# A change to a kernel

A Trainium2 kernel in raw Bass. Each change is traced through the code before it is run; then its result is given, and at the end why.

## The inputs

From the reference program:

~~~python
kernel_name = 'mk_decoder_postln_d1_seqx_r4_68b6b9'
~~~

The reference program's inputs, by name, type and shape:

~~~text
x: float32 [16, 112, 256]
ctx_1024: float32 [16, 375, 256]
L0_attn_ln0_w: float32 [256]
L0_attn_ln0_b: float32 [256]
L0_attn_ln1_w: float32 [4, 256]
L0_attn_ln1_b: float32 [4, 256]
L0_attn_ln2_w: float32 [4, 256]
L0_attn_ln2_b: float32 [4, 256]
L0_attn_time_decay: float32 [4, 256]
L0_attn_time_first: float32 [4, 256]
L0_attn_tmk: float32 [4, 256]
L0_attn_tmv: float32 [4, 256]
L0_attn_tmr: float32 [4, 256]
L0_attn_Wk: float32 [4, 256, 256]
L0_attn_Wv: float32 [4, 256, 256]
L0_attn_Wr: float32 [4, 256, 256]
L0_attn_Wo: float32 [4, 256, 256]
L0_attn_cmk: float32 [4, 256]
L0_attn_cmr: float32 [4, 256]
L0_attn_Wck: float32 [4, 1024, 256]
L0_attn_Wcv: float32 [4, 256, 1024]
L0_attn_Wcr: float32 [4, 256, 256]
L0_xattn_Wq: float32 [256, 256]
L0_xattn_bq: float32 [256]
L0_xattn_Wk: float32 [256, 256]
L0_xattn_bk: float32 [256]
L0_xattn_Wv: float32 [256, 256]
L0_xattn_bv: float32 [256]
L0_xattn_Wp: float32 [256, 256]
L0_xattn_bp: float32 [256]
L0_ffn_w_router: float32 [256, 8]
L0_ffn_w_gating: float32 [256, 8]
L0_ffn_w_gate: float32 [8, 256, 1024]
L0_ffn_w_up: float32 [8, 256, 1024]
L0_ffn_w_down: float32 [8, 1024, 256]
~~~

## The kernel

This version passes the check below. Parts that the changes do not touch are left out, as marked.

~~~python
from contextlib import ExitStack
import concourse.bass as bass
from concourse import mybir
from concourse.alu_op_type import AluOpType as ALU
FP32 = mybir.dt.float32
F32R = mybir.dt.float32r
ACT = mybir.ActivationFunctionType
AX = mybir.AxisListType
P = 128
B, T, C = 16, 112, 256
L, F = 4, 1024
CB = C // P
G = 4
GROUPS = B // G
STEPS = L * GROUPS
T1 = T + 1
EPS = 1e-5
NEVER = -1e38
MOST = 24.0
UNIT = -0.5 / C
# ... lines 21 to 25 left out
S = 375
STILES = 3
ST = S // STILES
CG = 2
H, D = 16, 16
E = 8
FB = F // P // 2
WH = 2 * CB * FB * P + FB * C
GATE_TEMP = 0.1
N = B * T
TILES = N // P
# ... lines 37 to 63 left out
def rwkv_phase(nc, g, io):
    ctx = ExitStack()
    with ctx:
        def sb(name, shape, dt=FP32):
            return ctx.enter_context(nc.sbuf_tensor(name, shape, dt))
        def sem(name):
            return ctx.enter_context(nc.semaphore(name))
        x = g["x"]
        ident = g["ident"]
# ... lines 73 to 79 left out
        eps, most = sb("eps", [P, 1]), sb("most", [P, 1])
        xn = {1: sb("xn1", [T, G, C]), 2: sb("xn2", [T, G, C])}
        st = {k: sb(f"st{k}", [T, G // 2, 6]) for k in (0, 1, 2)}
        moments = {k: st[k][:].rearrange("p i (e n) -> p (i e) n", n=3) for k in (0, 1, 2)}
        mean = {k: moments[k][:, :, 1] for k in (0, 1, 2)}
        m2 = {k: moments[k][:, :, 2] for k in (0, 1, 2)}
        lnv = {k: sb(f"lnv{k}", [T, G]) for k in (0, 1, 2)}
        y0 = {k: sb(f"y0{k}", [T, G]) for k in (0, 1, 2)}
        yy = {k: sb(f"yy{k}", [T, G]) for k in (0, 1, 2)}
        rstd = {k: sb(f"rstd{k}", [T, G]) for k in (0, 1, 2)}
        shift = sb("shift", [T, G])
# ... lines 91 to 103 left out
        lnden, rec = e2b[:, :, :, 1:T1], e1b[:, :, :, 1:T1]
# ... lines 105 to 110 left out
        pair = [ctx.enter_context(nc.psum_tensor(f"pair{i}", [P, 2, 512], FP32)) for i in range(4)]
# ... lines 112 to 114 left out
        w_in = {n: sem("w_in_" + n) for n in ("k", "v", "r", "o", "cr", "cv")}
        stage_in, whi_ready, wlo_ready = sem("stage_in"), sem("whi_ready"), sem("wlo_ready")
        const_set = sem("const_set")
        lnstat = {k: sem(f"lnstat{k}") for k in (0, 1, 2)}
        lnlog = {k: sem(f"lnlog{k}") for k in (0, 1, 2)}
        lny0 = {k: sem(f"lny0{k}") for k in (0, 1, 2)}
# ... lines 121 to 123 left out
        shift_ready = sem("shift_ready")
# ... lines 125 to 127 left out
        arg_ready, side_ready, exp_ready = sem("arg_ready"), sem("side_ready"), sem("exp_ready")
# ... lines 129 to 137 left out
        HIDDEN = (1, 0, 2, 1)
# ... lines 139 to 191 left out
            def did(ins):
                ins.then_inc(dve_step, 1)
                steps[0] += 1
                return steps[0]
            def after(n):
                dve.wait_ge(dve_step, n)
            def chunk(m):
                c = m % GROUPS
                return x[:, c * G:(c + 1) * G, :]
# ... lines 201 to 206 left out
            def rsqrt(k, m):
                dve.wait_ge(lny0[k], m + 1)
                after(did(dve.tensor_tensor(yy[k][:], y0[k][:], y0[k][:], ALU.mult)))
                after(did(dve.scalar_tensor_tensor(yy[k][:], m2[k], C * EPS, yy[k][:], ALU.add, ALU.mult)))
                after(did(dve.scalar_tensor_tensor(rstd[k][:], yy[k][:], -3.0 * C, y0[k][:], ALU.add, ALU.mult)))
            def normalise(k, out, xc, done=None):
                for i in range(G):
                    last = dve.tensor_scalar(out[:, i, :], xc[:, i, :], mean[k][:, i:i + 1], rstd[k][:, i:i + 1],
                                             ALU.subtract, ALU.mult)
                    if i < G - 1 or done is None:
                        n = did(last)
                if done is not None:
                    last.then_inc(done, 1)
                return n
# ... lines 221 to 394 left out
        def _(act):
# ... lines 396 to 416 left out
            def out(m, which, dst, done, func=ACT.Copy, scale=1.0):
                act.wait_ge(kvr_done, 3 * m + which + 1)
                act.activation(dst, pair[KVR[which]][:, :, 0:G * T].rearrange("p b (g t) -> p b g t", t=T), func,
                               scale=scale).then_inc(done, 1)
# ... lines 421 to 462 left out
            def gate(m):
# ... lines 464 to 466 left out
                act.activation(cth[:], pair[3][0:T].rearrange("p i (g c) -> p (i g) c", c=C), ACT.Tanh,
                               scale=0.5).then_inc(cth_ready, 1)
# ... lines 469 to 527 left out
        def _(pe):
            pe.wait_ge(const_set, 12)
            def turn(k, m, banks):
                pe.wait_ge(xn_ready[k], m + 1)
                for b in range(CB):
                    for i in range(G):
                        ins = pe.transpose(banks[:, b, i * T:(i + 1) * T], xn[k][:, i, b * P:(b + 1) * P],
                                           ident[0:T, 0:T])
                    ins.then_inc(turned[k], 1)
# ... lines 537 to 545 left out
            def tokens_out(banks, src, w, ready, count, waits):
                for i in range(G):
                    for b in range(CB):
                        if i == 0 and b < waits:
                            pe.wait_ge(ready, count + b + 1)
                        ins = pe.matmul(banks[0:T, i // 2, (i % 2) * C:(i % 2 + 1) * C], src[:, b, i, :], w[:, b, :],
                                        start=b == 0, stop=b == CB - 1)
                return ins
            def hidden(m, j):
                banks = pair[HIDDEN[j]]
# ... lines 556 to 584 left out
            for s in range(-3, STEPS + 1):
                m = s
                if valid(m):
                    pe.wait_ge(w_in["o"], 16 * (m // GROUPS + 1))
# ... lines 589 to 592 left out
                    tokens_out(pair[0], rw[m % 2], wo, wkv_ready, m, 1).then_inc(wo_done, 1)
                m = s - 1
                if valid(m):
                    pe.wait_ge(wlo_ready, 2 * (m // GROUPS) + 2)
                    pe.wait_ge(w_in["cv"], 16 * (m // GROUPS + 1))
# ... lines 598 to 622 left out
                if valid(m):
                    pe.wait_ge(w_in["cr"], 16 * (m // GROUPS + 1))
                    if m:
                        pe.wait_ge(cq_done, 2 * m)
                    tokens_out(pair[3], mixed["cr"], wcr, mix2_ready, 4 * m, CB).then_inc(cr_done, 1)
# ... lines 628 to 638 left out
                    pe.wait_ge(relu_done, 4 * m + 1)
                    hidden(m, 3)
def attention_phase(nc, g, io):
    ctx = ExitStack()
    with ctx:
        def sb(name, shape, dt=FP32):
            return ctx.enter_context(nc.sbuf_tensor(name, shape, dt))
# ... lines 646 to 693 stand in the diff
            i, c = n % G, n // G
            return i, (c if c < GROUPS else None), (c - 1 if c else None)
# ... lines 696 to 701 stand in the diff
                pool.memset(v[i][:, :, :, P:P + 1], 1.0).then_inc(const_set, 1)
            m = mask[:].rearrange("p (a b) -> p a b", b=D)
            pool.wait_ge(mask_set, 1)
            pool.affine_select(out=m, in_=m, compare_op=ALU.is_ge, fill=0.0, base=0, pattern=[[-D, P // D], [0, D]],
                               channel_multiplier=1).then_inc(mask_set, 1)
            pool.wait_ge(mask_set, 2)
            pool.affine_select(out=m, in_=m, compare_op=ALU.is_ge, fill=0.0, base=D - 1,
                               pattern=[[D, P // D], [0, D]], channel_multiplier=-1).then_inc(mask_set, 1)
        @block.sync
        def _(sp):
# ... lines 712 to 724 stand in the diff
            load_half(sp, g["raw"][0], io, 0, 0, g["raw_in"][0])
            for j in range(2, B // CG):
                sp.wait_ge(proj_done, CG * (j - 1))
                load_context(sp, io, ct, ct_in, j)
                if j * CG % G == 0 and j * CG // G >= 2:
                    c = j * CG // G
                    sp.wait_ge(sum_done, c - 1)
                    load_x(c)
            for c in range(GROUPS):
                sp.wait_ge(x2_ready, c + 1)
                sp.dma_start(io["x2"].rearrange("(s t) c -> t s c", t=T)[:, c * G:(c + 1) * G, :],
                             x[:, c * G:(c + 1) * G, :]).then_inc(g["x2_kept"], 16)
        @block.vector
        def _(dve):
            steps = [0]
            def did(ins):
                ins.then_inc(dve_step, 1)
                steps[0] += 1
                return steps[0]
            def after(n):
                dve.wait_ge(dve_step, n)
            def chunk(c):
# ... lines 747 to 846 stand in the diff
                dve.wait_ge(g["x2t_ready"], c + 1)
                after(did(dve.tensor_copy(g["xh"][:, :, cols], g["x2t"][:, :, cols])))
                dve.tensor_tensor(g["xl"][:, :, cols], g["x2t"][:, :, cols], g["xh"][:, :, cols], ALU.subtract)\
                    .then_inc(g["xl_ready"], 1)
            def low_weights(j):
# ... lines 852 to 867 stand in the diff
                    add_input(c1)
                if i == 2 and c1 is not None:
                    q_normalise(c1)
                if i == 3 and c2 is not None:
                    add_attention(c2)
# ... lines 873 to 885 stand in the diff
        @block.scalar
        def _(act):
            def v_out(s):
                act.wait_ge(proj_done, s + 1)
                if s >= 2:
# ... lines 891 to 914 stand in the diff
                    .then_inc(g["x2t_ready"], 1)
            def high_weights(j):
                if j == 0:
# ... lines 918 to 929 stand in the diff
                if i == 0 and c1 is not None:
                    rsqrt0(1, c1)
                if i == 3 and c2 is not None:
                    rsqrt0(2, c2)
                if i == 3 and c1 is not None:
                    act.wait_ge(q_turned, CB * (c1 + 1))
                    act.activation(qt[c1 % 2][:], qbanks[:, :, 0:G * T], ACT.Copy).then_inc(qt_ready, 1)
                if n + 1 < B:
# ... lines 938 to 949 stand in the diff
            act.wait_ge(g["r_done"], 1)
# ... lines 951 to 1025 stand in the diff
                        pe.wait_ge(g["x2t_ready"], c)
# ... lines 1027 to 1033 stand in the diff
            route(pe, kvp, g, EARLY)
def expert_phase(nc, g, io):
    ctx = ExitStack()
    with ctx:
        def sb(name, shape, dt=FP32):
            return ctx.enter_context(nc.sbuf_tensor(name, shape, dt))
        def sem(name):
            return ctx.enter_context(nc.semaphore(name))
        x, ident, raw, raw_in, x2_kept = g["x"], g["ident"], g["raw"], g["raw_in"], g["x2_kept"]
        eps = sb("eps4", [P, 1])
        xh, xl, xt, logit, acc = g["xh"], g["xl"], g["x2t"], g["logit"], g["acc"]
# ... lines 1045 to 1053 stand in the diff
        st, mv = sb("fst", [P, TILES, 6]), sb("fmv", [P, TILES, 2])
        lnv, y0, yy, rstd, shift = (sb(n, [P, TILES]) for n in ("flnv", "fy0", "fyy", "frstd", "fshift"))
        turned = ctx.enter_context(nc.psum_tensor("fbanks01", [P, 2, 512], FP32))
        bank = [turned[:, 0], turned[:, 1]]
        bank += [ctx.enter_context(nc.psum_tensor(f"fbank{i}", [P, 512], FP32)) for i in range(2, 8)]
        eps_set, xk_in = sem("feps_set"), sem("xk_in")
        x_turned, xt_ready, xl_ready, logit_ready = g["x2_turned"], g["x2t_ready"], g["xl_ready"], g["logit_ready"]
        larg_ready, lexp_ready, cw_ready = sem("larg_ready"), sem("lexp_ready"), sem("cw_ready")
# ... lines 1062 to 1065 left out
        lnstat, lnlog, lny0, shift_ready, out_ready, out_stored = (sem(n) for n in (
# ... lines 1067 to 1075 left out
        def tiles(c):
            return range(c * COLS // P, min((c + 1) * COLS, N) // P)
# ... lines 1078 to 1093 left out
        def _(pool):
            pool.memset(eps[:], EPS).then_inc(eps_set, 1)
        @block.sync
        def _(sp):
            load_half(sp, raw[1], io, 0, 1, raw_in[1])
            with sp.Fori(1, E) as e:
                for h in range(2):
                    sp.wait_ge(wh_ready, SPLIT_E * e - SPLIT_E + 3 * h + 3)
                    sp.wait_ge(wl_ready, SPLIT_E * e - SPLIT_E + 3 * h + 3)
                    load_half(sp, raw[h], io, e, h, raw_in[h])
            sp.wait_ge(x2_kept, 16 * GROUPS)
            sp.dma_start(xk[:], io["x2"].rearrange("(k p) c -> p k c", p=P)).then_inc(xk_in, 16)
            for c in range(GROUPS):
                k = slice(tiles(c).start, tiles(c).stop)
                sp.wait_ge(out_ready, c + 1)
                sp.dma_start(io["out"].rearrange("b t c -> (b t) c").rearrange("(k p) c -> p k c", p=P)[:, k, :],
                             acc[:, k, :]).then_inc(out_stored, 16)
            sp.wait_ge(out_stored, 16 * GROUPS)
        @block.vector
        def _(dve):
            steps = [0]
            def did(ins):
                ins.then_inc(dve_step, 1)
                steps[0] += 1
                return steps[0]
            def after(n):
                dve.wait_ge(dve_step, n)
            def split_x(c):
                cols = slice(c * G * T, (c + 1) * G * T)
                dve.wait_ge(xt_ready, c + 1)
                after(did(dve.tensor_copy(xh[:, :, cols], xt[:, :, cols])))
                dve.tensor_tensor(xl[:, :, cols], xt[:, :, cols], xh[:, :, cols], ALU.subtract).then_inc(xl_ready, 1)
            def low_weights(e, h, j):
                reached(dve, wh_ready, e * SPLIT_E + 3 * h + j + 1)
                reached(dve, down_done, e * DOWN_E + downs(h * GROUPS - GROUPS))
                dve.tensor_tensor(part(wl[h], j), part(raw[h], j), part(wh[h], j), ALU.subtract).then_inc(wl_ready, 1)
            def combine_weights():
                lf = logit[:].rearrange("p w k e -> p (w k) e")
                ct = cw[:].rearrange("p e k -> p k e")
# ... lines 1133 to 1162 left out
            def accumulate(e, t, start):
                for i, k in enumerate(tiles(t % GROUPS)):
                    if i % 2 == 0:
                        dve.wait_ge(down_done, e * DOWN_E + downs(t) + i // 2 + 1)
                    ps = bank[4 + 2 * (t % 2) + i // 2][:, (i % 2) * C:(i % 2 + 1) * C]
# ... lines 1168 to 1190 left out
            def final_stats(c):
                k = tiles(c)
                xc = xk[:, k.start:k.stop, :]
# ... lines 1194 to 1196 left out
                for i in k:
                    last = did(dve.bn_stats(st[:, i, :], xk[:, i, :]))
                after(last)
                for i in k:
                    last = dve.bn_aggr(mv[:, i, :], st[:, i, :])
# ... lines 1202 to 1227 left out
        def _(act):
# ... lines 1229 to 1265 left out
            def rsqrt0(c):
# ... lines 1267 to 1269 left out
                act.wait_ge(lnlog, c + 1)
                act.activation(y0[:, k], lnv[:, k], ACT.Exp, scale=-0.5).then_inc(lny0, 1)
            def final_norm(c):
                act.wait_ge(shift_ready, c + 1)
                for k in tiles(c):
                    ins = act.activation(acc[:, k, :], xk[:, k, :], ACT.Identity, bias=shift[:, k:k + 1],
                                         scale=rstd[:, k:k + 1])
# ... lines 1277 to 1333 left out
def build(nc, io):
    with ExitStack() as ctx:
        g = {
            "x": ctx.enter_context(nc.sbuf_tensor("x", [T, B, C], FP32)),
            "ident": ctx.enter_context(nc.sbuf_tensor("ident", [P, P], FP32)),
            "raw": [ctx.enter_context(nc.sbuf_tensor(f"raw{i}", [P, WH], FP32)) for i in range(2)],
            "ct_in": [ctx.enter_context(nc.semaphore(f"ct_in{i}")) for i in range(2)],
            "wkv_in": ctx.enter_context(nc.semaphore("wkv_in")),
            "raw_in": [ctx.enter_context(nc.semaphore(f"raw_in{i}")) for i in range(2)],
            "x2_kept": ctx.enter_context(nc.semaphore("x2_kept")),
        }
        for n in ("x2_turned", "x2t_ready", "xl_ready", "wh_ready", "wl_ready", "wrt_in", "r_done", "logit_ready"):
            g[n] = ctx.enter_context(nc.semaphore(n))
        g["stage"] = g["raw"][0][:, 0:CB * F]
        cols = CB * CG * S
# ... lines 1349 to 1351 left out
        g["xh"], g["xl"] = (ctx.enter_context(nc.sbuf_tensor(n, [P, CB, N], F32R)) for n in ("xh", "xl"))
        g["wh"], g["wl"] = ([ctx.enter_context(nc.sbuf_tensor(n, [P, WH], F32R))] for n in ("wh0", "wl0"))
        g["acc"] = ctx.enter_context(nc.sbuf_tensor("acc", [P, TILES, C], FP32))
        g["x2t"] = g["acc"][:].rearrange("p k c -> p (k c)").rearrange("p (b n) -> p b n", b=CB)
        g["wrt"] = ctx.enter_context(nc.sbuf_tensor("wrt", [P, CB, 2 * E], FP32))
        g["logit"] = ctx.enter_context(nc.sbuf_tensor("logit", [P, 2, TILES, E], FP32))
        attention_phase(nc, g, io)
        expert_phase(nc, g, io)
def lay_out(inputs):
    import numpy as np
    def rows(w):
        *lead, k, n = w.shape
        return np.ascontiguousarray(np.moveaxis(w.reshape(*lead, k // P, P, n), -3, -2))
    a = {k.removeprefix("L0_"): np.asarray(v) for k, v in inputs.items()}
    out = {"x": a["x"], "ln0_w": a["attn_ln0_w"], "ln0_b": a["attn_ln0_b"]}
    for n, name in (("k", "Wk"), ("v", "Wv"), ("r", "Wr"), ("o", "Wo"), ("ck", "Wck"), ("cr", "Wcr"), ("cv", "Wcv")):
        out["w_" + n] = rows(np.swapaxes(a["attn_" + name], -1, -2))
    prm = [a["attn_" + n] for n in ("ln1_w", "ln1_b", "tmk", "tmv", "tmr", "time_decay", "time_first", "ln2_w",
                                    "ln2_b", "cmk", "cmr")]
    out["prm"] = np.ascontiguousarray(np.stack(prm).reshape(len(prm), L, CB, P).transpose(3, 1, 2, 0))
# ... lines 1372 to 1379 stand in the diff
    return out
def kernel(**inputs):
    import concourse.bacc as bacc
    from concourse.bass_utils import run_bass_kernel_spmd
    nc = bacc.Bacc("TRN2", target_bir_lowering=False, num_devices=1)
    arrays = lay_out(inputs)
    io = {n: nc.dram_tensor(f"in_{n}", a.shape, mybir.dt.from_np(a.dtype), kind="ExternalInput").ap()
          for n, a in arrays.items()}
    io["x2"] = nc.dram_tensor("x2_kept", (N, C), FP32, kind="Internal").ap()
    io["out"] = nc.dram_tensor("out_x", (B, T, C), FP32, kind="ExternalOutput").ap()
    build(nc, io)
    r = run_bass_kernel_spmd(nc, [{f"in_{n}": a for n, a in arrays.items()}], core_ids=[0])
    return r.results[0]["out_x"]
~~~

## The check

Each version is built for the chip and then run in the instruction-level simulator with its race detector on. The run must end, and the outputs must be finite and agree with the reference within bounds. A version can fail by a data race, a semaphore race, a deadlock, NaN or inf, wrong values, a read of memory that it has not written, or a refusal by the build. The simulator fills memory that was never written with NaN and refuses most reads of bytes that still belong to an earlier tile.

## Change 1, to the kernel above

~~~diff
--- before.py
+++ after.py
@@ -646,48 +646,54 @@
         def sem(name):
             return ctx.enter_context(nc.semaphore(name))
         x, ident = g["x"], g["ident"]
-        wkv, bk, bv = g["wkv"], sb("bk", [ST, C]), sb("bv", [P, C])
-        mask = sb("mask", [P, P])
-        bvm = sb("bvm", [P, CB, P])
+        wkv, mask = g["wkv"], sb("mask", [P, P])
+        ones, onesr = sb("ones", [2, P]), sb("onesr", [2, P], F32R)
+        rows, rowm = sb("rows", [2, 3, C]), sb("rowm", [2, 3, C])
+        rowh, rowl, bias = (sb(n, [2, 3, C], F32R) for n in ("rowh", "rowl", "bias"))
+        bv = sb("bv", [P, CB, 2])
         ct = g["ct"] + [sb("ct1", [P, CB, CG * S])[:]]
         k = [sb(f"k{i}", [ST, STILES, C]) for i in range(2)]
         v = [sb(f"v{i}", [ST, STILES, CB, P + 1]) for i in range(2)]
         top, total, rec = (sb(n, [ST, STILES * H]) for n in ("top", "total", "rec"))
-        kc = sb("kc", [P, CB])
-        kvm = sb("kvm", [P, CB, P])
-        kvbd, kcbd = (sb(n, [P, 2 * G, CB, P]) for n in ("kvbd", "kcbd"))
+        kvbd = sb("kvbd", [P, 2 * G, CB, P])
+        kcm = sb("kcm", [P, 2 * G, CB, P // D])
         wq, wp = sb("wq", [P, CB, C]), sb("wp", [P, CB, C])
-        bq, bp = sb("bq", [T, C]), sb("bp", [T, C])
         eps = sb("eps3", [P, 1])
         xin = [sb(f"xin{i}", [T, G, C]) for i in range(2)]
-        st, mv = ({i: sb(f"{n}{i}", [T, G, w]) for i in (1, 2)} for n, w in (("ast", 6), ("amv", 2)))
-        lnv, y0, yy, rstd = ({i: sb(f"{n}{i}", [T, G]) for i in (1, 2)} for n in ("alnv", "ay0", "ayy", "arstd"))
+        st = {i: sb(f"ast{i}", [T, G // 2, 6]) for i in (1, 2)}
+        moments = {i: st[i][:].rearrange("p i (e n) -> p (i e) n", n=3) for i in (1, 2)}
+        mean = {i: moments[i][:, :, 1] for i in (1, 2)}
+        m2 = {i: moments[i][:, :, 2] for i in (1, 2)}
+        lnv, y0, yy, rstd, shift = ({i: sb(f"{n}{i}", [T, G]) for i in (1, 2)}
+                                    for n in ("alnv", "ay0", "ayy", "arstd", "ashift"))
         xt = sb("xt", [P, CB, G * T])
-        q = sb("q", [T, G, C])
-        qtop, qtotal, qrec = (sb(n, [T, G * H]) for n in ("qtop", "qtotal", "qrec"))
+        q = [sb(f"q{i}", [T, G, C]) for i in range(2)]
+        qtop, qtotal, qrec, drec = (sb(n, [T, G * H]) for n in ("qtop", "qtotal", "qrec", "drec"))
         qt = [sb(f"qt{i}", [P, CB, G * T]) for i in range(2)]
-        den, lnden, rden = (sb(n, [P, CB, G * T]) for n in ("den", "alnden", "rden"))
+        num = sb("num", [T, G, C])
         ot = sb("ot", [P, CB, G * T])
-        pj = sb("pj", [T, G, C])
         proj = ctx.enter_context(nc.psum_tensor("proj", [P, STILES, 512], FP32))
         kvp = ctx.enter_context(nc.psum_tensor("kvp", [P, 512], FP32))
         qbanks = ctx.enter_context(nc.psum_tensor("qbanks", [P, 2, 512], FP32))
         abanks = ctx.enter_context(nc.psum_tensor("abanks", [P, 2, 512], FP32))
-        wkv_in, b_in, ct_in = g["wkv_in"], sem("b_in"), g["ct_in"]
-        const_set, mask_set, bvm_ready = sem("aconst_set"), sem("mask_set"), sem("bvm_ready")
+        DEN = 2 * (P + 2)
+        dens = kvp[0:T, DEN:DEN + G * H]
+        wkv_in, ct_in = g["wkv_in"], g["ct_in"]
+        rows_in, bv_in, w_in = sem("rows_in"), sem("bv_in"), sem("aw_in")
+        const_set, mask_set = sem("aconst_set"), sem("mask_set")
+        bias_ready, pbias_done = sem("bias_ready"), sem("pbias_done")
         proj_done, kv_done = sem("proj_done"), sem("kv_done")
         v_ready, arg_ready, exp_ready, k_ready = sem("v_ready"), sem("karg_ready"), sem("kexp_ready"), sem("k_ready")
-        kbias_done, kc_ready, bd_ready = sem("kbias_done"), sem("kc_ready"), sem("bd_ready")
-        w_in = sem("aw_in")
+        bd_ready = sem("bd_ready")
         xin_in = [sem(f"xin_in{i}") for i in range(2)]
         sum_done = sem("sum_done")
-        lnstat, lnlog, lny0 = ({i: sem(f"{n}{i}") for i in (1, 2)} for n in ("alnstat", "alnlog", "alny0"))
+        lnstat, lnlog, lny0, shift_ready = ({i: sem(f"{n}{i}") for i in (1, 2)}
+                                            for n in ("alnstat", "alnlog", "alny0", "ashift_ready"))
         x1_ready, x1_turned, xt_ready = sem("x1_ready"), sem("x1_turned"), sem("xt_ready")
-        q_done, qbias_done, qarg_ready, qexp_ready, q_ready = (sem(n) for n in (
-            "q_done", "qbias_done", "qarg_ready", "qexp_ready", "q_ready"))
-        q_turned, qt_ready, den_done, num_done = sem("q_turned"), sem("qt_ready"), sem("aden_done"), sem("num_done")
-        den_read, rden_ready, ot_ready = sem("den_read"), sem("rden_ready"), sem("ot_ready")
-        pj_done, pj_read, x2_ready = sem("pj_done"), sem("pj_read"), sem("x2_ready")
+        q_done, qarg_ready, qexp_ready, q_ready = (sem(n) for n in ("q_done", "qarg_ready", "qexp_ready", "q_ready"))
+        q_turned, qt_ready, num_done, o_ready = sem("q_turned"), sem("qt_ready"), sem("num_done"), sem("o_ready")
+        o_turned, ot_ready = sem("o_turned"), sem("ot_ready")
+        pj_done, x2_added, x2_ready = sem("pj_done"), sem("x2_added"), sem("x2_ready")
         dve_step = sem("adve_step")
         SLOTS = B + G
         def stage(n):
@@ -696,6 +702,7 @@
         block = ctx.enter_context(nc.Block())
         @block.gpsimd
         def _(pool):
+            pool.memset(ones[:], 1.0).then_inc(const_set, 1)
             pool.memset(eps[:], EPS).then_inc(const_set, 1)
             pool.memset(mask[:], 1.0).then_inc(mask_set, 1)
             for i in range(2):
@@ -712,13 +719,12 @@
             xv = io["x"].rearrange("b t c -> t b c")
             def load_x(c):
                 sp.dma_start(xin[c % 2][:], xv[:, c * G:(c + 1) * G, :]).then_inc(xin_in[c % 2], 16)
-            sp.dma_start(bk[:], io["bk"].partition_broadcast(ST)).then_inc(b_in, 16)
-            sp.dma_start(bv[:], io["bv"].partition_broadcast(P)).then_inc(b_in, 16)
+            for j, name in enumerate(("bk", "bq", "bp")):
+                sp.dma_start(rows[:, j, :], io[name].partition_broadcast(2)).then_inc(rows_in, 16)
+            sp.dma_start(bv[:], io["bv"]).then_inc(bv_in, 16)
             load_x(0)
             for tile, name in ((wq, "wq"), (wp, "wp")):
                 sp.dma_start(tile[:], io[name]).then_inc(w_in, 16)
-            for tile, name in ((bq, "bq"), (bp, "bp")):
-                sp.dma_start(tile[:], io[name].partition_broadcast(T)).then_inc(w_in, 16)
             load_x(1)
             load_context(sp, io, ct, ct_in, 1)
             sp.dma_start(g["wrt"][:], io["wrt"]).then_inc(g["wrt_in"], 16)
@@ -747,100 +753,94 @@
                 return x[:, c * G:(c + 1) * G, :]
             def tiles(banks):
                 return banks[0:T].rearrange("p i (g c) -> p (i g) c", c=C)
-            def over_tokens(t):
-                return t[:].unsqueeze(1).broadcast_to([T, G, C])
             def heads(t):
-                return t[:].rearrange("p t (h d) -> p (t h) d", d=D)
+                return t.rearrange("p t (h d) -> p (t h) d", d=D)
+            def head_banks(banks):
+                return banks[0:T].rearrange("p i (h d) -> p (i h) d", d=D)
             def spread(t):
                 return t[:].unsqueeze(2).broadcast_to([t.shape[0], t.shape[1], D])
+            def split_rows(j, n):
+                r = slice(j, j + n)
+                after(did(dve.tensor_copy(rowh[:, r], rows[:, r])))
+                n1 = did(dve.tensor_tensor(rowl[:, r], rows[:, r], rowh[:, r], ALU.subtract))
+                n2 = did(dve.tensor_scalar(rowm[:, r], rowh[:, r], ident[0:2, 0:1], None, ALU.mult))
+                after(max(n1, n2))
+                dve.scalar_tensor_tensor(bias[:, r], rowl[:, r], ident[0:2, 1:2], rowm[:, r], ALU.mult, ALU.add)\
+                    .then_inc(bias_ready, 1)
+            def output_bias():
+                dve.wait_ge(pbias_done, 1)
+                after(did(dve.tensor_tensor(rows[:, 2, :], kvp[0:2, 0:C], rows[:, 2, :], ALU.add)))
+                split_rows(2, 1)
             def block_diagonals(s):
                 ps = kvp[:, 0:CB * (P + 1)].rearrange("p (b n) -> p b n", b=CB)
                 o = s % (2 * G)
-                dve.wait_ge(kc_ready, s + 1)
-                if s:
-                    dve.wait_ge(bd_ready, 2 * s)
+                dve.wait_ge(kv_done, s + 1)
                 if s >= 2 * G:
                     dve.wait_ge(num_done, s // G - 1)
-                n = did(dve.tensor_tensor(kvm[:], ps[:, :, 0:P], mask[:].unsqueeze(1).broadcast_to([P, CB, P]), ALU.mult))
-                for b in range(CB):
-                    did(dve.tensor_scalar(kcbd[:, o, b, :], mask[:], kc[:, b:b + 1], None, ALU.mult))
-                after(n)
-                for b in range(CB):
-                    dve.scalar_tensor_tensor(kvbd[:, o, b, :], bvm[:, b, :], kc[:, b:b + 1], kvm[:, b, :],
-                                             ALU.mult, ALU.add).then_inc(bd_ready, 1)
+                dve.tensor_tensor(kvbd[:, o], ps[:, :, 0:P], mask[:].unsqueeze(1).broadcast_to([P, CB, P]), ALU.mult)\
+                    .then_inc(bd_ready, 1)
+                dve.tensor_tensor(kcm[:, o], ps[:, :, P:P + 1].broadcast_to([P, CB, P // D]),
+                                  mask[:, 0:P:D].unsqueeze(1).broadcast_to([P, CB, P // D]), ALU.mult)\
+                    .then_inc(bd_ready, 1)
             def k_arguments(s):
-                ks = k[s % 2]
-                dve.wait_ge(v_ready, s + 1)
+                ks = k[s % 2][:]
+                ps = proj[0:ST, :, 0:C]
+                dve.wait_ge(proj_done, s + 1)
+                after(did(dve.tensor_reduce(top[:].rearrange("p (t h) -> p t h", h=H),
+                                            ps.rearrange("p t (h d) -> p t h d", d=D), AX.X, ALU.max)))
                 if s >= 2:
                     dve.wait_ge(kv_done, s - 1)
-                if s:
-                    dve.wait_ge(k_ready, s)
-                dve.tensor_tensor(ks[:], proj[0:ST, :, 0:C], bk[:].unsqueeze(1).broadcast_to([ST, STILES, C]),
-                                  ALU.add).then_inc(kbias_done, 1)
-                dve.wait_ge(kbias_done, s + 1)
-                after(did(dve.tensor_reduce(top[:], heads(ks), AX.X, ALU.max)))
-                dve.tensor_tensor(heads(ks), heads(ks), spread(top), ALU.subtract).then_inc(arg_ready, 1)
+                dve.tensor_tensor(ks.rearrange("p t (h d) -> p t h d", d=D), ps.rearrange("p t (h d) -> p t h d", d=D),
+                                  top[:].rearrange("p (t h) -> p t h", h=H).unsqueeze(3)
+                                  .broadcast_to([ST, STILES, H, D]), ALU.subtract).then_inc(arg_ready, 1)
             def k_normalise(s):
-                ks = k[s % 2]
+                ks = k[s % 2][:]
                 dve.wait_ge(exp_ready, s + 1)
                 after(did(dve.tensor_reduce(total[:], heads(ks), AX.X, ALU.add)))
                 after(did(dve.reciprocal(rec[:], total[:])))
                 dve.tensor_tensor(heads(ks), heads(ks), spread(rec), ALU.mult).then_inc(k_ready, 1)
             def stats(i, c):
                 xc = chunk(c)
-                for j in range(G):
-                    n = did(dve.bn_stats(st[i][:, j, :], xc[:, j, :]))
-                after(n)
-                for j in range(G):
-                    last = dve.bn_aggr(mv[i][:, j, :], st[i][:, j, :])
-                    if j < G - 1:
-                        did(last)
-                last.then_inc(lnstat[i], 1)
-            def normalise(i, c, done):
-                xc = chunk(c)
+                for j in range(G // 2):
+                    dve.bn_stats(st[i][:, j, :], xc[:, 2 * j:2 * j + 2, :].rearrange("p g c -> p c g"))\
+                        .then_inc(lnstat[i], 1)
+            def rsqrt(i, c):
                 dve.wait_ge(lny0[i], c + 1)
                 after(did(dve.tensor_tensor(yy[i][:], y0[i][:], y0[i][:], ALU.mult)))
-                after(did(dve.scalar_tensor_tensor(yy[i][:], mv[i][:, :, 1], EPS, yy[i][:], ALU.add, ALU.mult)))
-                after(did(dve.tensor_scalar(yy[i][:], yy[i][:], -0.5, 1.5, ALU.mult, ALU.add)))
+                after(did(dve.scalar_tensor_tensor(yy[i][:], m2[i], C * EPS, yy[i][:], ALU.add, ALU.mult)))
+                after(did(dve.tensor_scalar(yy[i][:], yy[i][:], UNIT, 1.5, ALU.mult, ALU.add)))
                 after(did(dve.tensor_tensor(rstd[i][:], yy[i][:], y0[i][:], ALU.mult)))
-                for j in range(G):
-                    last = dve.tensor_scalar(xc[:, j, :], xc[:, j, :], mv[i][:, j, 0:1], rstd[i][:, j:j + 1],
-                                             ALU.subtract, ALU.mult)
-                    if j < G - 1:
-                        did(last)
-                last.then_inc(done, 1)
+                dve.scalar_tensor_tensor(shift[i][:], mean[i], -1.0, rstd[i][:], ALU.mult, ALU.mult)\
+                    .then_inc(shift_ready[i], 1)
             def add_input(c):
                 dve.wait_ge(xin_in[c % 2], 16 * (c // 2 + 1))
                 dve.tensor_tensor(chunk(c), chunk(c), xin[c % 2][:], ALU.add).then_inc(sum_done, 1)
                 dve.wait_ge(sum_done, c + 1)
                 stats(1, c)
             def q_arguments(c):
-                if c:
-                    dve.wait_ge(q_turned, CB * c)
+                qc = q[c % 2][:]
                 dve.wait_ge(q_done, c + 1)
-                dve.tensor_tensor(q[:], tiles(qbanks), over_tokens(bq), ALU.add).then_inc(qbias_done, 1)
-                dve.wait_ge(qbias_done, c + 1)
-                after(did(dve.tensor_reduce(qtop[:], heads(q), AX.X, ALU.max)))
-                dve.tensor_tensor(heads(q), heads(q), spread(qtop), ALU.subtract).then_inc(qarg_ready, 1)
+                after(did(dve.tensor_reduce(qtop[:], head_banks(qbanks), AX.X, ALU.max)))
+                if c >= 2:
+                    dve.wait_ge(o_turned, CB * (c - 1))
+                dve.tensor_tensor(heads(qc), head_banks(qbanks), spread(qtop), ALU.subtract).then_inc(qarg_ready, 1)
             def q_normalise(c):
+                qc = q[c % 2][:]
                 dve.wait_ge(qexp_ready, c + 1)
-                after(did(dve.tensor_reduce(qtotal[:], heads(q), AX.X, ALU.add)))
+                after(did(dve.tensor_reduce(qtotal[:], heads(qc), AX.X, ALU.add)))
                 after(did(dve.reciprocal(qrec[:], qtotal[:])))
-                dve.tensor_tensor(heads(q), heads(q), spread(qrec), ALU.mult).then_inc(q_ready, 1)
+                dve.tensor_tensor(heads(qc), heads(qc), spread(qrec), ALU.mult).then_inc(q_ready, 1)
             def attend(c):
-                dve.wait_ge(rden_ready, c + 1)
-                after(did(dve.tensor_tensor(den[:], den[:], rden[:], ALU.mult)))
-                after(did(dve.scalar_tensor_tensor(den[:], den[:], 2.0, rden[:], ALU.subtract, ALU.mult)))
+                qc = q[c % 2][:]
                 dve.wait_ge(num_done, c + 1)
-                after(did(dve.tensor_tensor(den[:], den[:], abanks[:, :, 0:G * T], ALU.mult)))
-                if c:
-                    dve.wait_ge(pj_done, c)
-                dve.tensor_tensor(ot[:], qt[c % 2][:], den[:], ALU.subtract).then_inc(ot_ready, 1)
+                after(did(dve.reciprocal(drec[:], dens)))
+                after(did(dve.tensor_tensor(heads(num[:]), head_banks(abanks), spread(drec), ALU.mult)))
+                dve.wait_ge(q_turned, CB * (c + 1))
+                dve.tensor_tensor(qc, qc, num[:], ALU.add).then_inc(o_ready, 1)
             def add_attention(c):
                 dve.wait_ge(pj_done, c + 1)
-                dve.tensor_tensor(pj[:], tiles(abanks), over_tokens(bp), ALU.add).then_inc(pj_read, 1)
-                dve.wait_ge(pj_read, c + 1)
-                after(did(dve.tensor_tensor(chunk(c), chunk(c), pj[:], ALU.add)))
+                dve.tensor_tensor(chunk(c), chunk(c), tiles(abanks), ALU.add).then_inc(x2_added, 1)
+                dve.wait_ge(x2_added, c + 1)
                 stats(2, c)
             def split_x2(c):
                 cols = slice(c * G * T, (c + 1) * G * T)
@@ -852,16 +852,17 @@
                 dve.wait_ge(g["wh_ready"], j + 1)
                 dve.tensor_tensor(part(g["wl"][0], j), part(g["raw"][0], j), part(g["wh"][0], j), ALU.subtract)\
                     .then_inc(g["wl_ready"], 1)
+            dve.wait_ge(const_set, 4)
+            after(did(dve.tensor_copy(onesr[:], ones[:])))
+            dve.wait_ge(rows_in, 48)
+            split_rows(0, 2)
             dve.wait_ge(mask_set, 3)
-            dve.wait_ge(b_in, 32)
-            dve.tensor_tensor(bvm[:], bv[:].rearrange("p (b c) -> p b c", b=CB),
-                              mask[:].unsqueeze(1).broadcast_to([P, CB, P]), ALU.mult).then_inc(bvm_ready, 1)
-            dve.wait_ge(bvm_ready, 1)
-            dve.wait_ge(w_in, 64)
             for n in range(SLOTS):
                 i, c1, c2 = stage(n)
                 if n < B:
                     k_arguments(n)
+                if n == 0:
+                    output_bias()
                 if 0 < n <= B:
                     block_diagonals(n - 1)
                 if i == 0 and c1 is not None:
@@ -873,13 +874,13 @@
                 if n < B:
                     k_normalise(n)
                 if i == 0 and c1 is not None:
-                    normalise(1, c1, x1_ready)
+                    rsqrt(1, c1)
                 if i == 1 and c2 is not None:
                     attend(c2)
                 if i == 1 and c1 is not None:
                     q_arguments(c1)
                 if i == 3 and c2 is not None:
-                    normalise(2, c2, x2_ready)
+                    rsqrt(2, c2)
                 if B < n < B + GROUPS:
                     split_x2(n - B - 1)
                     low_weights(n - B - 1)
@@ -891,24 +892,17 @@
                     act.wait_ge(kv_done, s - 1)
                 act.activation(v[s % 2][:, :, :, 0:P], proj[0:ST, :, C:2 * C].rearrange("p t (b c) -> p t b c", b=CB),
                                ACT.Copy).then_inc(v_ready, 1)
-            def sums_out(s):
-                act.wait_ge(kv_done, s + 1)
-                if s:
-                    act.wait_ge(bd_ready, 2 * s)
-                act.activation(kc[:], kvp[:, P:2 * P + 2:P + 1], ACT.Copy).then_inc(kc_ready, 1)
             def rsqrt0(i, c):
-                act.wait_ge(lnstat[i], c + 1)
-                act.activation(lnv[i][:], mv[i][:, :, 1], ACT.Ln, bias=eps[0:T, :]).then_inc(lnlog[i], 1)
+                act.wait_ge(lnstat[i], G // 2 * (c + 1))
+                act.activation(lnv[i][:], m2[i], ACT.Ln, bias=eps[0:T, :], scale=1.0 / C).then_inc(lnlog[i], 1)
                 act.wait_ge(lnlog[i], c + 1)
                 act.activation(y0[i][:], lnv[i][:], ACT.Exp, scale=-0.5).then_inc(lny0[i], 1)
-            def denominator_out(c):
-                act.wait_ge(den_done, c + 1)
-                if c:
-                    act.wait_ge(ot_ready, c)
-                act.activation(lnden[:], abanks[:, :, 0:G * T], ACT.Ln).then_inc(den_read, 1)
-                act.activation(den[:], abanks[:, :, 0:G * T], ACT.Copy).then_inc(den_read, 1)
-                act.wait_ge(den_read, 2 * c + 1)
-                act.activation(rden[:], lnden[:], ACT.Exp, scale=-1.0).then_inc(rden_ready, 1)
+            def normalise(i, c, done):
+                act.wait_ge(shift_ready[i], c + 1)
+                for j in range(c * G, (c + 1) * G):
+                    ins = act.activation(x[:, j, :], x[:, j, :], ACT.Identity, bias=shift[i][:, j % G:j % G + 1],
+                                         scale=rstd[i][:, j % G:j % G + 1])
+                ins.then_inc(done, 1)
             def x2_out(c):
                 act.wait_ge(g["x2_turned"], CB * (c + 1))
                 act.activation(g["x2t"][:, :, c * G * T:(c + 1) * G * T], qbanks[:, :, 0:G * T], ACT.Copy)\
@@ -918,12 +912,10 @@
                     act.wait_ge(g["raw_in"][0], 48)
                 act.activation(part(g["wh"][0], j), part(g["raw"][0], j), ACT.Copy).then_inc(g["wh_ready"], 1)
             act.preload_act_table_set(LN_EXP)
-            act.wait_ge(const_set, 3)
+            act.wait_ge(const_set, 4)
             v_out(0)
             for n in range(SLOTS):
                 i, c1, c2 = stage(n)
-                if 0 < n <= B:
-                    sums_out(n - 1)
                 if n < B:
                     act.wait_ge(arg_ready, n + 1)
                     act.activation(k[n % 2][:], k[n % 2][:], ACT.Exp).then_inc(exp_ready, 1)
@@ -938,12 +930,16 @@
                     v_out(n + 1)
                 if i == 1 and c1 is not None:
                     act.wait_ge(qarg_ready, c1 + 1)
-                    act.activation(q[:], q[:], ACT.Exp).then_inc(qexp_ready, 1)
-                if i == 0 and c2 is not None:
-                    denominator_out(c2)
+                    act.activation(q[c1 % 2][:], q[c1 % 2][:], ACT.Exp).then_inc(qexp_ready, 1)
+                if i == 1 and c2 is not None:
+                    act.wait_ge(o_turned, CB * (c2 + 1))
+                    act.activation(ot[:], abanks[:, :, 0:G * T], ACT.Copy).then_inc(ot_ready, 1)
                 if i == 0 and c1 is not None:
+                    normalise(1, c1, x1_ready)
                     act.wait_ge(x1_turned, CB * (c1 + 1))
                     act.activation(xt[:], qbanks[:, :, 0:G * T], ACT.Copy).then_inc(xt_ready, 1)
+                if i == 3 and c2 is not None:
+                    normalise(2, c2, x2_ready)
                 if B <= n < B + GROUPS - 1:
                     x2_out(n - B)
                     high_weights(n - B)
@@ -951,75 +947,94 @@
             logits_out(act, kvp, g, EARLY)
         @block.tensor
         def _(pe):
+            def add_bias(out, j, tokens):
+                return pe.matmul(out, onesr[:, 0:tokens], bias[:, j, :], start=False, stop=True)
             def project(s):
                 if s % CG == 0:
                     j = s // CG
                     pe.wait_ge(ct_in[j % 2], 16 * (j // 2 + 1))
                 if s:
-                    pe.wait_ge(kbias_done, s)
+                    pe.wait_ge(arg_ready, s)
                     pe.wait_ge(v_ready, s)
                 c0 = (s % CG) * S
                 for t in range(STILES):
                     for b in range(CB):
-                        ins = pe.matmul(proj[0:ST, t, :], ct[(s // CG) % 2][:, b, c0 + t * ST:c0 + (t + 1) * ST],
-                                        wkv[:, b, :], start=b == 0, stop=b == CB - 1)
+                        pe.matmul(proj[0:ST, t, :], ct[(s // CG) % 2][:, b, c0 + t * ST:c0 + (t + 1) * ST],
+                                  wkv[:, b, :], start=b == 0, stop=False)
+                if s == 0:
+                    pe.wait_ge(bias_ready, 1)
+                for t in range(STILES):
+                    ins = add_bias(proj[0:ST, t, 0:C], 0, ST)
                 ins.then_inc(proj_done, 1)
-            def turn(src, done):
+            def turn(banks, src, done):
                 for b in range(CB):
                     for i in range(G):
-                        ins = pe.transpose(qbanks[:, b, i * T:(i + 1) * T], src[:, i, b * P:(b + 1) * P], ident[0:T, 0:T])
+                        ins = pe.transpose(banks[:, b, i * T:(i + 1) * T], src[:, i, b * P:(b + 1) * P], ident[0:T, 0:T])
                     ins.then_inc(done, 1)
-            def tokens_out(banks, src, w, done):
+            def tokens_out(banks, src, w, j, done):
                 for i in range(G):
+                    out = banks[0:T, i // 2, (i % 2) * C:(i % 2 + 1) * C]
                     for b in range(CB):
-                        ins = pe.matmul(banks[0:T, i // 2, (i % 2) * C:(i % 2 + 1) * C], src[:, b, i * T:(i + 1) * T],
-                                        w[:, b, :], start=b == 0, stop=b == CB - 1)
+                        pe.matmul(out, src[:, b, i * T:(i + 1) * T], w[:, b, :], start=b == 0, stop=False)
+                    ins = add_bias(out, j, T)
                 ins.then_inc(done, 1)
-            def by_heads(mat, c, done):
-                for b in range(CB):
-                    for i in range(G):
-                        ins = pe.matmul(abanks[:, b, i * T:(i + 1) * T], mat[:, (c * G + i) % (2 * G), b, :],
-                                        qt[c % 2][:, b, i * T:(i + 1) * T], start=True, stop=True)
-                ins.then_inc(done, 1)
+            def by_heads(c):
+                for i in range(G):
+                    o = (c * G + i) % (2 * G)
+                    for b in range(CB):
+                        qb = qt[c % 2][:, b, i * T:(i + 1) * T]
+                        pe.matmul(abanks[0:T, i // 2, (i % 2) * C + b * P:(i % 2) * C + (b + 1) * P], qb,
+                                  kvbd[:, o, b, :], start=True, stop=True)
+                        ins = pe.matmul(dens[:, i * H + b * (H // CB):i * H + (b + 1) * (H // CB)], qb,
+                                        kcm[:, o, b, :], start=True, stop=True)
+                ins.then_inc(num_done, 1)
             pe.wait_ge(wkv_in, 16)
+            pe.wait_ge(const_set, 4)
             project(0)
-            pe.wait_ge(w_in, 64)
+            pe.wait_ge(w_in, 32)
+            pe.wait_ge(bv_in, 16)
+            for b in range(CB):
+                ins = pe.matmul(kvp[0:2, 0:C], bv[:, b, :], wp[:, b, :], start=b == 0, stop=b == CB - 1)
+            ins.then_inc(pbias_done, 1)
             for n in range(SLOTS):
                 i, c1, c2 = stage(n)
                 if i == 1 and c1 is not None:
                     pe.wait_ge(xt_ready, c1 + 1)
-                    tokens_out(qbanks, xt, wq, q_done)
-                if i == 1 and c2 is not None:
-                    pe.wait_ge(den_read, 2 * (c2 + 1))
-                    by_heads(kvbd, c2, num_done)
+                    tokens_out(qbanks, xt, wq, 1, q_done)
                 if i == 2 and c2 is not None:
                     pe.wait_ge(ot_ready, c2 + 1)
-                    tokens_out(abanks, ot, wp, pj_done)
+                    pe.wait_ge(bias_ready, 2)
+                    tokens_out(abanks, ot, wp, 2, pj_done)
                 if i == 3 and c1 is not None:
                     pe.wait_ge(q_ready, c1 + 1)
-                    turn(q, q_turned)
+                    turn(qbanks, q[c1 % 2], q_turned)
                 if n + 1 < B:
                     project(n + 1)
                 if i == 0 and c2 is not None:
                     pe.wait_ge(bd_ready, 2 * n)
                     pe.wait_ge(qt_ready, c2 + 1)
                     if c2:
-                        pe.wait_ge(pj_read, c2)
-                    by_heads(kcbd, c2, den_done)
+                        pe.wait_ge(x2_added, c2)
+                    by_heads(c2)
                 if n < B:
                     pe.wait_ge(k_ready, n + 1)
                     if n:
                         pe.wait_ge(bd_ready, 2 * n)
+                    else:
+                        pe.wait_ge(bias_ready, 2)
                     for b in range(CB):
                         for t in range(STILES):
                             ins = pe.matmul(kvp[:, b * (P + 1):(b + 1) * (P + 1)], k[n % 2][:, t, b * P:(b + 1) * P],
                                             v[n % 2][:, t, b, :], start=t == 0, stop=t == STILES - 1)
                     ins.then_inc(kv_done, 1)
+                if i == 1 and c2 is not None:
+                    pe.wait_ge(o_ready, c2 + 1)
+                    turn(abanks, q[c2 % 2], o_turned)
                 if i == 0 and c1 is not None:
                     pe.wait_ge(x1_ready, c1 + 1)
                     if c1:
                         pe.wait_ge(qt_ready, c1)
-                    turn(x[:, c1 * G:(c1 + 1) * G, :], x1_turned)
+                    turn(qbanks, x[:, c1 * G:(c1 + 1) * G, :], x1_turned)
                 if B <= n < B + GROUPS - 1:
                     c = n - B
                     if c:
@@ -1027,7 +1042,7 @@
                     else:
                         pe.wait_ge(qt_ready, GROUPS)
                     pe.wait_ge(x2_ready, c + 1)
-                    turn(x[:, c * G:(c + 1) * G, :], g["x2_turned"])
+                    turn(qbanks, x[:, c * G:(c + 1) * G, :], g["x2_turned"])
             pe.wait_ge(g["wrt_in"], 16)
             pe.wait_ge(g["x2t_ready"], GROUPS - 1)
             pe.wait_ge(bd_ready, 2 * B)
@@ -1045,9 +1060,11 @@
         top, total, rec = (sb(n, [P, 2 * TILES]) for n in ("ltop", "ltotal", "lrec"))
         cw = sb("cw", [P, E, TILES])
         cws, cwr = sb("cws", [P, TILES]), sb("cwr", [P, TILES])
+        sb("gap_w", [P, 8])
         wh, wl = g["wh"] + [sb("wh1", [P, WH], F32R)], g["wl"] + [sb("wl1", [P, WH], F32R)]
         sil = [sb(f"sil{i}", [P, COLS]) for i in range(2)]
         hf = [sb(f"hf{i}", [P, COLS]) for i in range(2)]
+        sb("gap_h", [P, 56])
         hh = [sb(f"hh{i}", [P, FB, COLS], F32R) for i in range(2)]
         hl = [sb(f"hl{i}", [P, FB, COLS], F32R) for i in range(2)]
         xk = sb("xk", [P, TILES, C])
@@ -1372,8 +1389,9 @@
     out["ctx_t"] = np.ascontiguousarray(a["ctx_1024"].reshape(B * S, CB, P).transpose(2, 1, 0))
     out["wkv"] = np.concatenate([rows(a["xattn_Wk"].T), rows(a["xattn_Wv"].T)], axis=-1)
     out["wq"], out["wp"] = rows(a["xattn_Wq"].T), rows(a["xattn_Wp"].T)
-    for n in "kvqp":
+    for n in "kqp":
         out["b" + n] = a["xattn_b" + n]
+    out["bv"] = np.ascontiguousarray(np.repeat(a["xattn_bv"].reshape(CB, P).T[:, :, None], 2, axis=2))
     out["wrt"] = np.concatenate([rows(a["ffn_w_router"]), rows(a["ffn_w_gating"])], axis=-1)
     for n in ("w_gate", "w_up", "w_down"):
         out[n] = a["ffn_" + n]
~~~

### Trace

1. Hunks in order.
   - Declarations: `bk`, `bvm`, `kvm`, `kcbd`, `kc`, `den`, `lnden`, `rden`, `pj` go. `ones`, `onesr`, `rows`, `rowm`, `rowh`, `rowl`, `bias`, `kcm`, `num`, `drec`, `shift` and a second `q` come. `dens = kvp[0:T, 260:324]` shares bank `kvp`.
   - Pool: one more memset counted in `const_set`. SP: `rows_in`, `bv_in`, and `w_in` down to 32.
   - Vector: `split_rows` and `output_bias` are new. `block_diagonals`, `k_arguments`, `stats`, `rsqrt`, `q_arguments`, `attend` and `add_attention` are rewritten.
   - Scalar: `sums_out` and `denominator_out` are removed. `normalise` and a copy into `ot` are added.
   - PE: bias matmuls, a bias product in `kvp[0:2, 0:C]`, a new `by_heads`, and a transpose of `q` into `abanks`.
   - Expert phase: two gap tensors, 32 + 224 bytes. Host: `bv` laid out as [P, CB, 2].

2. Counts. `const_set` receives `ones`, `eps` and two `v` memsets, which is 4, and all new waits ask for 4. `rows_in` gets 3·16 = 48, `w_in` 2·16 = 32, `bv_in` 16. Each matches its wait.

3. Is the split bias right? Both partitions of `rows` hold the same row. `bias` is `rowl*ident[:,1] + rowh*ident[:,0]`, so partition 0 holds the high part and partition 1 the low part. A column of two ones sums them. `onesr` and `bias` are both F32R and are written by Vector before `bias_ready`. `project(0)` waits `bias_ready, 1`. The bias matmul uses `start=False` on columns whose bits were set by the b=0 matmul of the same bank, so it adds.

4. Is the value bias lost? Numerator over denominator gives the bias exactly once, so `bv @ wp` may move into the output bias. `output_bias` adds `kvp[0:2, 0:C]` to `rows[:, 2]`, and `split_rows(2, 1)` raises `bias_ready` to 2. Both `tokens_out(abanks...)` and the first kv matmul wait for 2. The algebra holds: the old `den` ended as −1/den and was subtracted, while the new code adds `num/den`.

5. Statistics. `bn_stats` over "p c g" separates two tokens into even and odd, giving count, mean and M2. `scale=1.0 / C`, `C * EPS` and `UNIT` agree with M2 = C·var. `lnstat` rises by 2 per group, and the wait is `G // 2 * (c + 1)`. `shift` is −mean·rstd, so Identity with scale and bias is the norm.

6. Do the q buffers survive? `q_arguments(c)` overwrites `q[c%2]` after `o_turned >= 2(c-1)`, so group c−2 has been turned. `attend(c)` rewrites `qc` after `q_turned >= 2(c+1)`. For c=0, 2 and 3 these are the right counts.

7. Deadlock? Slot 4 (i=0, c1=1, c2=0): `by_heads(0)` needs `bd_ready 8` and `qt_ready 1`, both from slots 3 and 4. Slot 5: Vector runs `k_normalise(5)` and `attend(0)`, PE runs kv(5) and then waits `o_ready 1`, and Scalar waits `o_turned 2`. Slot 6: PE waits `ot_ready 1`. Slot 16: `bd_ready 32` equals 2B, reached by `block_diagonals(15)`. No cycle appears.

8. Space. Attention loses about 28 KiB per partition (`kcbd` 8, three `den` tiles 10.5, `pj` 4, biases and masks) and gains about 25 KiB (five 3 KiB rows tiles, `q`, `num`, `ones`). PSUM stays at 3+1+2+2 = 8 banks.

9. Bank `kvp` now also holds `dens`. Does anything keep a PE write away from the Vector read of `dens`? `attend` has `dve.wait_ge(num_done, c + 1)` and then `dve.reciprocal(drec[:], dens)`. PE writes `kvp[:, 0:258]` in the kv matmuls after `k_ready, n + 1` and `bd_ready, 2 * n`. In slot 5 Vector's order is `k_arguments(5)`, `block_diagonals(4)` (bd_ready 10), `k_normalise(5)` (k_ready 6), `attend(0)`. Both PE waits are satisfied before the reciprocal starts. PE's next wait on `attend` is `o_ready`, which comes after the kv matmuls. So kv(5), a run of six fp32 matmuls over 128 output partitions, has no order against the read of `kvp[0:112, 260:324]`. The bytes are disjoint, but bank and quadrants are the same. The Trainium skill's PSUM page says that a TensorE write and a VectorE read in one bank and quadrant collide even at disjoint columns.

10. Same question at slots 9, 13 and 17. Slot 9: kv(9) needs `k_ready 10` and `bd_ready 18`, both given before `attend(1)`. Slot 13 is alike. Slot 17 has no kv matmul, since n ≥ B. Three groups are exposed.

11. Bank `proj`. The old `k_arguments` began with `dve.wait_ge(v_ready, s + 1)`, so Scalar had left the banks before Vector read them. The new one begins with `dve.wait_ge(proj_done, s + 1)`. `v_out(s)` on Scalar waits `proj_done, s + 1` too, and reads `proj[0:ST, :, C:2 * C]` of the same three banks. At s=0 one increment releases both engines, Vector for columns 0:256 and Scalar for 256:512, in the same quadrants. Nothing orders the two. The same skill page counts a ScalarE read beside a VectorE read of one bank as a collision. This occurs from the first trip on.

12. Remaining banks. `qbanks`: `q_arguments` reads it, and the next writer waits `q_ready`. `abanks`: Vector reads `num`, PE transposes after `o_ready`, Scalar copies after `o_turned`, PE writes after `ot_ready`, Vector reads after `pj_done`, and `by_heads` waits `x2_added`. These are ordered whole-bank. The block-diagonal reads of `kvp` are closed by `bd_ready, 2 * n` before `by_heads` or kv.

13. `rstd` and `shift` are overwritten by `rsqrt(i, c+1)` only after `lny0`, raised by a Scalar instruction queued behind `normalise(i, c)`. The Scalar queue is strict FIFO per the skill, so this closes.

14. Weighing. Arithmetic, counts, space and byte-level order hold. Two bank-level orders are missing: Vector against Scalar in `proj` at s=0, met first, and Vector against PE in `kvp` from slot 5. If the detector compares only bytes, the version would pass, since the columns are disjoint. Since the check counts bank conflicts as races, a data race is the likelier end, in `proj` first.

Verdict before the run: it fails with a data race (chance of passing: 40 in 100).

### Result

The version failed with a data race.

~~~text
PsumBankConflict: PSUM bank conflict (core 0): Activation READ(proj) and the earlier DVE READ(proj) both use PSUM bank 0, partitions 0-31, and nothing orders them: the earlier instruction is DVE instruction #869 and engine Activation is only synchronized with DVE instructions through #868.
Prior Instruction I-5723 : DVE TensorReduce wait:S[proj_done]>=1 out=[dt.float32@top_set:[[48, 125], [1, 48]]] in=[dt.float32@proj_set:[[1536, 125], [512, 3], [16, 16], [1, 16]]] op=AluOpType.max axis=AxisListType.X  update:S[adve_step]++1
Current Instruction I-6174 : ACT Activation wait:S[proj_done]>=1 out=[dt.float32@v0_set:[[774, 125], [129, 6], [1, 128]]] in=[dt.float32@proj_set+256:[[1536, 125], [512, 3], [1, 256]], 0, 1, 0] func=ActivationFunctionType.Copy  update:S[v_ready]++1
~~~

## Trying a fix

Step 11 found it. DVE #869, the `TensorReduce` into `top`, and the `v0` copy in `v_out(0)` both wait only for `proj_done` at 1. Restoring `v_ready` in `k_arguments` orders them. Steps 9 and 10 name the same slip in `kvp`; the `o_ready` wait must precede kv.

~~~diff
--- before.py
+++ after.py
@@ -786,5 +786,5 @@
                 ks = k[s % 2][:]
                 ps = proj[0:ST, :, 0:C]
-                dve.wait_ge(proj_done, s + 1)
+                dve.wait_ge(v_ready, s + 1)
                 after(did(dve.tensor_reduce(top[:].rearrange("p (t h) -> p t h", h=H),
                                             ps.rearrange("p t (h d) -> p t h d", d=D), AX.X, ALU.max)))
@@ -1017,4 +1017,7 @@
                         pe.wait_ge(x2_added, c2)
                     by_heads(c2)
+                if i == 1 and c2 is not None:
+                    pe.wait_ge(o_ready, c2 + 1)
+                    turn(abanks, q[c2 % 2], o_turned)
                 if n < B:
                     pe.wait_ge(k_ready, n + 1)
@@ -1028,7 +1031,4 @@
                                             v[n % 2][:, t, b, :], start=t == 0, stop=t == STILES - 1)
                     ins.then_inc(kv_done, 1)
-                if i == 1 and c2 is not None:
-                    pe.wait_ge(o_ready, c2 + 1)
-                    turn(abanks, q[c2 % 2], o_turned)
                 if i == 0 and c1 is not None:
                     pe.wait_ge(x1_ready, c1 + 1)
~~~

`v_ready` implies `proj_done` and puts Vector's reads of `proj` after Scalar's. `o_ready` follows the reciprocal, so kv(5), kv(9) and kv(13) no longer meet the read of `dens`. `attend` needs only earlier PE work, and Scalar reaches `v_out(s)` without `k_arguments(s)`, so no cycle is seen. No count or space total changes. Left-out lines and a numerical or ordering fault hidden by the early stop remain the risk. Chance of passing: 77 in 100.

The patched version passed the check.

The run confirms that the patched version passes; it was not run on a chip. The patch cures the fault in `proj` and gives up the overlap of Vector's key reads with Scalar's value copy. The `kvp` edits were not tested alone, so they are not proven. They order more than needed there: kv(5), kv(9) and kv(13) wait for all of `attend`, though only the reciprocal reads `dens`.

## Why change 1 failed

The deciding rule is that two engines may not use one PSUM bank and quadrant unordered, even for reads at disjoint columns. It stands in the message and on the Trainium skill's PSUM page. Before the change `dve.wait_ge(v_ready, s + 1)` stood in front of Vector's read of these banks.

A chip would be harmed too where the reads overlap: the page reports `PSUM_COLLISION` and wrong data for ScalarE-read with VectorE-read. Not run on a chip.

The trace in hindsight. The forecast of the trace was right. Step 11 decided it, and its pair is the printed one. The result settles step 14's doubt about a detector that "compares only bytes": between two engines in PSUM it works by bank and partition group. Steps 9 and 10 name a second pair, Vector's reciprocal of `dens` against the kv matmuls of slots 5, 9 and 13. The first run stopped earlier, so no message shows this pair. In the patched version PE waits `o_ready, c2 + 1` and turns `q` before the kv matmuls of those slots.

To carry over. When a change removes a wait between two engines that use one PSUM bank, or adds an access to such a bank, check the order, even where the columns differ, by bank and 32-partition quadrant, reads against reads included, and look for one increment that releases both engines.
